# A change to a kernel

A Trainium2 kernel in raw Bass. Each change is traced through the code before it is run; then its result is given, and at the end why.

## The inputs

From the reference program:

~~~python
kernel_name = 'mk_vit_tower_d1_tok_img768_r4_f9647e'
~~~

The reference program's inputs, by name, type and shape:

~~~text
x: float32 [16, 3, 96, 96]
L0_tok_conv_w: float32 [192, 3, 16, 16]
L0_tok_conv_b: float32 [192]
L0_tok_pos_table: float32 [1024, 192]
L0_attn_norm1_w: float32 [192]
L0_attn_in_proj_W: float32 [192, 1025]
L0_attn_conv_w: float32 [640, 4]
L0_attn_conv_b: float32 [640]
L0_attn_dt_bias: float32 [1]
L0_attn_A_log: float32 [1]
L0_attn_D: float32 [1]
L0_attn_ssm_norm_w: float32 [384]
L0_attn_out_proj_W: float32 [384, 192]
L0_attn_norm2_w: float32 [192]
L0_attn_mlp_W1: float32 [192, 768]
L0_attn_mlp_W2: float32 [768, 192]
L0_ffn_Wg: float32 [192, 8]
L0_ffn_W1: float32 [8, 192, 384]
L0_ffn_b1: float32 [8, 384]
L0_ffn_W2: float32 [8, 384, 192]
L0_ffn_b2: float32 [8, 192]
~~~

## The kernel

This version passes the check below. Parts that the changes do not touch are left out, as marked.

~~~python
from contextlib import ExitStack
import concourse.bass as bass
from concourse import mybir
ALU = mybir.AluOpType
ACT = mybir.ActivationFunctionType
AX = mybir.AxisListType
F32 = mybir.dt.float32
F32R = mybir.dt.float32r
BF16 = mybir.dt.bfloat16
U32 = mybir.dt.uint32
P = 128
IMAGES, LENGTH = 16, 36
T = IMAGES * LENGTH
# ... lines 14 to 16 left out
INNER = 384
IC = INNER // P
STATE = 128
TAPS = 4
# ... lines 21 to 24 left out
FC = FF // P
EXPERTS = 8
HID = 384
HC = HID // P
EPS = 1e-5
TILES = [(k * P, min(P, T - k * P)) for k in range((T + P - 1) // P)]
NT = len(TILES)
HALF_TILES = [range(0, 2), range(2, NT)]
HALVES = [(0, 2 * P), (2 * P, T - 2 * P)]
NORM_TILES = [range(0, 2), range(2, NT - 1), range(NT - 1, NT)]
SHORT = TILES[-1][1]
PER = 3
GROUP = PER * LENGTH
GROUPS = [(g * GROUP, min(GROUP, T - g * GROUP)) for g in range((T + GROUP - 1) // GROUP)]
NG = len(GROUPS)
FULL = T // GROUP
LAST = T - FULL * GROUP
LAST_ORDER = [0, 1, 2, 4, 3]
WIDE = 96
EARLY = P * 2 // LENGTH * LENGTH
PARTS = [(0, EARLY), (EARLY, T - EARLY)]
B_, C_, X0 = 0, 1, 2
CONV_SRC = [3, 4, 0, 1, 2]
# ... lines 48 to 57 stand in the diff
A_COLS = 2 * P + D
B_COLS = T - 2 * P
HIDDEN_PAST = -1000.0
V_CONVW = 0
V_CONVB = V_CONVW + NQ * TAPS
V_N1A = V_CONVB + NQ
V_N1C = V_N1A + 1
V_N2A = V_N1C + 1
V_N2C = V_N2A + 1
V_SSM = V_N2C + 1
V_DTB = V_SSM + IC
V_ALOG = V_DTB + 1
V_D = V_ALOG + 1
V_WGA = V_D + 1
V_WGC = V_WGA + EXPERTS
V_BIAS = V_WGC + EXPERTS
V_ALL = V_BIAS + D
EXPERT_W1 = 2 * HID
EXPERT_W2 = HC * D
SPREAD = 32 + EXPERTS
THIRD = 96
STACK = THIRD + EXPERTS
WHOLE = 72
def build(nc, patches_a, patches_b, position, vectors, in_x, in_z, out_proj, mlp1, mlp2, first, second, b2,
          out):
    with ExitStack() as ctx:
        def sb(name, shape, dt=F32):
            return ctx.enter_context(nc.sbuf_tensor(name, shape, dt))
        def sem(name):
            return ctx.enter_context(nc.semaphore(name))
        bank = [ctx.enter_context(nc.psum_tensor(f"bank{i}", [P, 512], F32)) for i in range(8)]
        TILE_BANK = bank[0:5]
        WORK = bank[5:8]
        TURN = [(bank[0][:, 0:256], bank[1][0:REST, 0:256]), (bank[0][:, 0:384], bank[2][0:REST, 0:384])] + \
            2 * [(bank[0][:, 0:256], bank[1][0:REST, 0:256]), (bank[2][:, 0:384], bank[3][0:REST, 0:384])]
# ... lines 93 to 101 stand in the diff
            return first_bank[0:GROUP, n * GROUP:n * GROUP + m] if n < 4 else \
                second_bank[0:GROUP, (n - 4) * GROUP:(n - 4) * GROUP + m]
        def scan_pair(n, m, first_bank, second_bank):
            return first_bank[0:m, n * GROUP:n * GROUP + m] if n < 4 else \
                second_bank[0:m, (n - 4) * GROUP:(n - 4) * GROUP + m]
        pt_flat = sb("pt", [P, PATCH_CHUNKS * (T + D)])
        pt_a = pt_flat[:, 0:PATCH_CHUNKS * A_COLS].rearrange("p (c n) -> p c n", c=PATCH_CHUNKS)
        pt_b = pt_flat[:, PATCH_CHUNKS * A_COLS:].rearrange("p (c n) -> p c n", c=PATCH_CHUNKS)
        pos = sb("pos", [P, NT, D])
        vec = sb("vec", [P, V_ALL])
        w_in = sb("w_in", [P, 2, PROJ])
        w_out = sb("w_out", [P, IC, D])
        w_m1 = sb("w_m1", [P, 2, FF])
        w_m2 = sb("w_m2", [P, FC, D])
        w_e1 = [sb(f"w_e1{s}", [P, EXPERT_W1 + HC]) for s in range(2)]
        w_e2 = [sb(f"w_e2{s}", [P, HC, D]) for s in range(2)]
        b2_sb = sb("b2_sb", [STACK, D])
        in_h = sb("in_h", [P, 2, PROJ], F32R)
        in_l = sb("in_l", [P, 2, PROJ], F32R)
        w_dt = sb("w_dt", [P, 2, 2], F32R)
        out_w = sb("out_w", [P, IC, D])
# ... lines 123 to 132 left out
        after = sb("after", [GROUP, GROUP])
# ... lines 134 to 155 left out
        xraw = sb("xraw", [P, NQ, T])
        hid = sb("hid", [P, FC, T])
        conv = hid[:, 0:NQ, :]
        diag = hid[:, NQ, 0:TAPS * P].rearrange("p (k n) -> p k n", k=TAPS)
# ... lines 160 to 166 left out
        dtv = sb("dtv", [GROUP, NG])
        dt_abs = sb("dt_abs", [GROUP, NG])
        dt_exp = sb("dt_exp", [GROUP, NG])
        dt_ln = sb("dt_ln", [GROUP, NG])
        dt_pos = sb("dt_pos", [GROUP, NG])
        dt = sb("dt", [GROUP, NG])
        exp_a = sb("exp_a", [GROUP, 1])
        da_after, decay, mix = (
            t[0:GROUP, :, :].rearrange("p k n -> p (k n)")[:, 0:NG * GROUP].rearrange("p (g n) -> p g n", g=NG)
            for t in (rows, res, acc))
        xt = xraw[0:GROUP, :, :].rearrange("p q t -> p (q t)")[:, 0:NG * INNER].rearrange(
            "p (g c) -> p g c", g=NG)
# ... lines 179 to 207 left out
        past_short, past_mix = sem("past_short"), sem("past_mix")
# ... lines 209 to 222 left out
        proj_done, based, proj_used = sem("proj_done"), sem("based"), sem("proj_used")
        dtc_done, dt_in, dt_soft, da_ready = sem("dtc_done"), sem("dt_in"), sem("dt_soft"), sem("da_ready")
        a_ready, seg_done, exp_done = sem("a_ready"), sem("seg_done"), sem("exp_done")
        tapped, pool_conv, z_used = sem("tapped"), sem("pool_conv"), sem("z_used")
        diag_ready, diag_done, diag_used = sem("diag_ready"), sem("diag_done"), sem("diag_used")
        silu_done = sem("silu_done")
        g_done, mix_raw, mix_done = sem("g_done"), sem("mix_raw"), sem("mix_done")
        xt_done, xt_even, xt_odd = sem("xt_done"), sem("xt_even"), sem("xt_odd")
# ... lines 231 to 248 left out
        MLP_UPS = 2 * FC
        UPS = 2 * HC
        LAG = 2
# ... lines 252 to 266 left out
        def _(sp):
# ... lines 268 to 282 left out
            for e in range(2):
                sp.dma_start(w_e1[e][:, :], first[e]).then_inc(ld_e1[e], 16)
                sp.dma_start(w_e2[e][:, :, :], second[e]).then_inc(ld_e2[e], 16)
            sp.wait_ge(up_used, MLP_UPS + UPS + HC)
            sp.dma_start(w_e1[0][:, :], first[2]).then_inc(ld_e1[0], 16)
# ... lines 288 to 296 left out
            sp.wait_ge(up_used, MLP_UPS + 2 * UPS)
            sp.dma_start(w_e1[1][:, :], first[3]).then_inc(ld_e1[1], 16)
# ... lines 299 to 303 left out
            with sp.Fori(0, PERIODS // 2 - 1) as i:
                for s in range(2):
                    sp.wait_ge(up_used, i * (2 * UPS) + (MLP_UPS + (s + 3) * UPS))
                    sp.dma_start(w_e1[s][:, :], first[bass.ds(i * 2 + (s + 4), 1), :, :].rearrange(
# ... lines 308 to 318 left out
        def _(pool):
            own = [0]
            def link(ins):
                own[0] += 1
                ins.then_inc(pool_own, 1)
                pool.wait_ge(pool_own, own[0])
            g = nc.gpsimd
            def power(t, a, b):
                g.tensor_tensor(t[:, a:b], t[:, a:b], minus_half[:, 0:b - a], ALU.pow).then_inc(power_done, 1)
            link(g.memset(ident[:, :], 0.0))
            g.affine_select(out=ident[:, :], in_=ident[:, :], compare_op=ALU.not_equal, fill=1.0, base=0,
                            pattern=[[-1, P]], channel_multiplier=1).then_inc(consts, 1)
            g.memset(ones[:, :], 1.0).then_inc(consts, 1)
            g.memset(minus_half[:, :], -0.5).then_inc(consts, 1)
            for m, low, high in ((upto, (0, 0), (0, 1)), (after, (-1, -1), (LENGTH - 1, 0))):
                v = m[:, :].rearrange("r (j c) -> r j c", j=PER)
                link(g.memset(m[:, :], 1.0))
                link(g.affine_select(out=v, in_=v, compare_op=ALU.is_ge, fill=0.0, base=low[0],
                                     pattern=[[-LENGTH, PER], [low[1], LENGTH]], channel_multiplier=1))
                g.affine_select(out=v, in_=v, compare_op=ALU.is_ge, fill=0.0, base=high[0],
                                pattern=[[LENGTH, PER], [high[1], LENGTH]],
                                channel_multiplier=-1).then_inc(consts, 1)
            g.iota(column[:, :], pattern=[[1, EXPERTS]], base=0, channel_multiplier=0,
# ... lines 342 to 347 stand in the diff
            link(g.affine_select(out=picked[:, :], in_=picked[:, :], compare_op=ALU.not_equal, fill=1.0, base=-1,
                                 pattern=[[0, P]], channel_multiplier=1))
            link(g.affine_select(out=picked[:, :], in_=picked[:, :], compare_op=ALU.not_equal, fill=1.0, base=-33,
                                 pattern=[[0, P]], channel_multiplier=1))
            g.tensor_scalar(pick[:, :], picked[:, :], 1.0, 0.0, ALU.mult, ALU.add).then_inc(pick_ready, 1)
            pool.wait_ge(consts, 6)
            g.tensor_scalar(ident_mask[:, :], ident[0:GROUP, 0:GROUP], 1.0, 0.0, ALU.mult, ALU.add)\
                .then_inc(mask_ready, 1)
            g.tensor_scalar(past[:, :], upto[:, :], -HIDDEN_PAST, HIDDEN_PAST, ALU.mult, ALU.add)\
                .then_inc(mask_ready, 1)
            def biased(a, b):
                part = pos[:, a:b, :]
                g.tensor_tensor(part, part, vec[:, V_BIAS:V_ALL].rearrange("p (a d) -> p a d", a=1).broadcast_to(
                    [P, b - a, D]), ALU.add).then_inc(pos_biased, 1)
            pool.wait_ge(ld_vec, 16)
            pool.wait_ge(ld_pos, 16)
            biased(0, 2)
            g.tensor_scalar(skip[:, :], ident[0:GROUP, 0:GROUP], vec[0:GROUP, V_D:V_D + 1], 0.0, ALU.mult,
                            ALU.add).then_inc(skip_ready, 1)
            pool.wait_ge(a_ready, 1)
# ... lines 368 to 371 left out
            pool.wait_ge(ld_pos_rest, 16)
            pool.wait_ge(in_lo, 2)
            for k in HALF_TILES[1]:
                biased(k, k + 1)
            pool.wait_ge(base_ready, 2)
            power(ustd, 2, NT)
            link(g.tensor_scalar(rstd[:, :], mv[:, :, 1], 1.0, EPS, ALU.mult, ALU.add))
            power(rstd, 0, NT)
            def pool_taps(item):
                t0, m = PARTS[CONV_ITEMS[item][1]]
                cv = conv[:, POOLED, t0:t0 + m].rearrange("p (i l) -> p i l", l=LENGTH)
                pool.wait_ge(based, item + 1)
                for k in range(1, TAPS):
                    xv = xraw[:, k, t0:t0 + m].rearrange("p (i l) -> p i l", l=LENGTH)
                    ins = g.tensor_tensor(cv[:, :, k:], xv[:, :, 0:LENGTH - k], cv[:, :, k:], ALU.add)
                    if k < TAPS - 1:
                        link(ins)
                    else:
                        ins.then_inc(pool_conv, 1)
            for j in range(2):
# ... lines 392 to 406 stand in the diff
                    .then_inc(mix_done, 1)
            pool.wait_ge(m1_hi, 1)
            g.tensor_tensor(m1_l[:, 0, :], w_m1[:, 0, :], m1_h[:, 0, :].bitcast(F32), ALU.subtract)\
                .then_inc(m1_lo, 1)
            def mlp_factors(n):
                tiles = HALF_TILES[n]
                pool.wait_ge(ss4_done, tiles.stop)
                t = ss4[:, tiles.start:tiles.stop]
                link(g.tensor_scalar(t, t, 1.0 / D, EPS, ALU.mult, ALU.add))
                power(ss4, tiles.start, tiles.stop)
            pool.wait_ge(ss3_base, 1)
            power(ss3, 0, 2)
            mlp_factors(0)
            pool.wait_ge(ss3_most, 1)
            pool.wait_ge(ss3_base, 2)
            power(ss3, 2, NT)
            pool.wait_ge(m2_hi, 1)
            g.tensor_tensor(m2[:, :, 1, :], w_m2[:, :, :], m2[:, :, 0, :].bitcast(F32), ALU.subtract)\
                .then_inc(m2_lo, 1)
            mlp_factors(1)
# ... lines 427 to 443 left out
        def _(act):
# ... lines 445 to 454 left out
            for k in range(TAPS):
                w = V_CONVW + CONV_SRC[DIAGONAL] * TAPS + TAPS - 1 - k
                a.activation(diag[:, k, :], ident[:, :], ACT.Copy, scale=vec[:, w:w + 1]).then_inc(diag_ready, 1)
            act.wait_ge(ld_in, 16)
            for c0, c1 in IN_COLUMNS:
                a.copy(in_h[:, :, c0:c1], w_in[:, :, c0:c1]).then_inc(in_hi, 1)
            def turn_high(n):
                t0, m = HALVES[n % 2]
                srcA, srcB = (src[:, 0:m] for src in TURN[n])
                act.wait_ge(turned, n + 1)
                if n < 4:
                    scaleA, scaleB = norm_scale(n)
                    a.activation(xa_h[:, t0:t0 + m], srcA, ACT.Copy, scale=scaleA).then_inc(turned_hi, 1)
                    a.activation(xc[0:REST, t0:t0 + m], srcB, ACT.Copy, scale=scaleB).then_inc(turned_hi, 1)
                else:
                    a.copy(xa_h[:, t0:t0 + m], srcA).then_inc(turned_hi, 1)
                    a.copy(xc[0:REST, t0:t0 + m], srcB).then_inc(turned_hi, 1)
            def take_conv(n):
                q, h = CONV_ITEMS[n]
                t0, m = PARTS[h]
                src = bank[CONV_BANK[n]][:, 0:m]
                w = V_CONVW + CONV_SRC[q] * TAPS + TAPS - 1
                b = V_CONVB + CONV_SRC[q]
                act.wait_ge(proj_done, n + 1)
# ... lines 479 to 485 stand in the diff
                             bias=vec[:, b:b + 1]).then_inc(based, 1)
            def take_gate(n):
                j, h = GATE_ITEMS[n]
                t0, m = PARTS[h]
                act.wait_ge(proj_done, len(CONV_ITEMS) + n + 1)
                a.activation(zs[:, j, t0:t0 + m], GATE_BANK[n][:, 0:m], ACT.Silu).then_inc(z_used, 1)
            def take_diagonal():
                q, h = CONV_ITEMS[DIAGONAL_ITEM]
                t0, m = PARTS[h]
                b = V_CONVB + CONV_SRC[q]
                act.wait_ge(diag_done, 1)
                a.activation(conv[:, q, t0:t0 + m], bank[CONV_BANK[DIAGONAL_ITEM]][:, 0:m], ACT.Identity,
                             bias=vec[:, b:b + 1]).then_inc(diag_used, 1)
            def silu(q, done, count):
                act.wait_ge(done, count)
                a.activation(conv[:, q, :], conv[:, q, :], ACT.Silu).then_inc(silu_done, 1)
            def scale_out(c):
                a.activation(out_w[:, c, :], w_out[:, c, :], ACT.Copy,
                             scale=vec[:, V_SSM + c:V_SSM + c + 1]).then_inc(out_scaled, 1)
            turn_high(0)
# ... lines 506 to 514 left out
            scale_out(0)
            scale_out(1)
            take_diagonal()
            take_conv(5)
            scale_out(2)
            act.wait_ge(dt_in, 2)
            link(a.activation(dt_abs[:, :], dtv[:, :], ACT.Abs, bias=vec[0:GROUP, V_DTB:V_DTB + 1]))
            link(a.activation(dt_exp[:, :], dt_abs[:, :], ACT.Exp, scale=-1.0))
            a.activation(dt_ln[:, :], dt_exp[:, :], ACT.Ln, bias=1.0).then_inc(dt_soft, 1)
            for n in range(6, 10):
                take_conv(n)
            act.wait_ge(seg_done, 1)
            a.activation(decay[:, 0:4, :].rearrange("p g t -> p (g t)"), SEG[0][0:GROUP, 0:4 * GROUP],
                         ACT.Exp).then_inc(exp_done, 1)
            act.wait_ge(seg_done, 2)
            a.activation(decay[:, 4, :], SEG[1][0:GROUP, 0:GROUP], ACT.Exp).then_inc(exp_done, 1)
            a.activation(decay[0:LAST, FULL, 0:LAST], SEG[1][0:LAST, GROUP:GROUP + LAST], ACT.Exp)\
                .then_inc(exp_done, 1)
            a.preload_act_table_set("silu_and_others")
            silu(B_, proj_used, 4)
            silu(C_, proj_used, 5)
# ... lines 536 to 542 stand in the diff
                m = GROUPS[n][1]
                act.wait_ge(xt_done, n + 1)
                a.copy(xt[0:m, n, :], XT[n % 4][0:m, 0:INNER]).then_inc(xt_even, 1)
                if n == 0:
                    take_gate(2)
                    take_gate(3)
                elif n == 2:
                    take_gate(4)
                else:
                    take_gate(5)
            def output_square(n):
                t0, m = GROUPS[n]
                act.wait_ge(yz_done, n + 1)
                a.activation(yz2[:, :, t0:t0 + m], yz[:, :, t0:t0 + m], ACT.Square).then_inc(yz_sq, 1)
            def stream_squares(k):
                m = TILES[k][1]
                act.wait_ge(res_done, k + 1)
                if k:
                    act.wait_ge(ss4_done, k)
                a.activation(squares[0:m, :], res[0:m, k, :], ACT.Square, accum_out=ss4[0:m, k:k + 1])\
                    .then_inc(ss4_done, 1)
# ... lines 564 to 574 left out
            for n in range(NG - 1):
                output_square(n)
            a.preload_act_table_set("gelu_and_others")
            output_square(NG - 1)
# ... lines 579 to 604 left out
            for n in range(FC, MLP_UPS):
                gelu(work(n), n - FC, 1, n + 1, 0.0)
                mlp_high(n)
            def expert_gelu(s, j, ups):
                h, c = divmod(j, HC)
                gelu(work(j), s * HC + c, h, ups, w_e1[s][:, EXPERT_W1 + c:EXPERT_W1 + c + 1])
            def expert_high(s, j, before):
                h, c = divmod(j, HC)
                t0, m = HALVES[h]
                if isinstance(before, int) and before == 0:
                    act.wait_ge(up_used, MLP_UPS + j + 1 if h == 0 else MLP_UPS + UPS + j - HC + 1)
                else:
                    act.wait_ge(scaled, before + (j + 1 - UPS))
                a.copy(hid_h[:, s * HC + c, t0:t0 + m], hid[:, s * HC + c, t0:t0 + m]).then_inc(hid_hi, 1)
            turn_high(4)
            for j in range(2 * HC):
                expert_gelu(j // HC, j % HC, MLP_UPS + j + 1)
                if j == HC - 1:
                    turn_high(5)
            expert_high(0, 0, 0)
            act.wait_ge(gate_done, 1)
            for (t0, m), bk in zip(HALVES, (bank[1], bank[4])):
                a.copy(scoreT[:, t0:t0 + m], bk[0:2 * EXPERTS, 0:m]).then_inc(gate_read, 1)
            expert_high(0, 1, 0)
            expert_gelu(0, HC, MLP_UPS + UPS + 1)
            expert_high(0, 2, 0)
            expert_gelu(0, HC + 1, MLP_UPS + UPS + 2)
            act.wait_ge(gap_done, 1)
            a.activation(th[:, :], gap[:, :], ACT.Tanh, scale=0.5).then_inc(th_done, 1)
            expert_gelu(0, HC + 2, MLP_UPS + UPS + 3)
            for j in range(HC):
                expert_gelu(1, HC + j, MLP_UPS + UPS + HC + j + 1)
                expert_high(0, HC + j, 0)
            act.wait_ge(cwT_done, 1)
            for t0, t1, bk in GATE_T:
                a.copy(cwT[:, t0:t1], bk[0:EXPERTS, 0:t1 - t0]).then_inc(cwT_copy, 1)
            act.wait_ge(zeroed, 1)
            act.wait_ge(cwT_copy, 2)
            a.copy(cs[0:EXPERTS, :], cwT).then_inc(cwT_hi, 1)
            high1(0, 32)
            expert_high(1, 0, UPS)
# ... lines 646 to 664 stand in the diff
            expert(1, (EXPERTS - 1) * UPS, None, 16 * (EXPERTS // 2))
        @block.vector
        def _(dve):
            v = nc.vector
            own = [0]
            def step(ins):
                own[0] += 1
                ins.then_inc(dve_own, 1)
            def link(ins):
                step(ins)
                dve.wait_ge(dve_own, own[0])
            for small in (mv, rstd, ustd, ss3, ss4, dtv, gs):
                step(v.memset(small[:], 1.0))
            dve.wait_ge(ld_vec, 16)
            wg = vec[:, V_WGA:V_BIAS].rearrange("p (a e) -> p a e", a=2)
            link(v.tensor_copy(wg_both[:, :, 0:EXPERTS], wg))
            v.tensor_tensor(wg_both[:, :, EXPERTS:], wg, wg_both[:, :, 0:EXPERTS].bitcast(F32), ALU.subtract)\
                .then_inc(wg_ready, 1)
            def in_low(j):
                dve.wait_ge(in_hi, j + 1)
                c0, c1 = IN_COLUMNS[j]
# ... lines 686 to 726 left out
            def tap(item, k):
# ... lines 728 to 730 left out
                xv = bank[CONV_BANK[item]][:, 0:m].rearrange("p (i l) -> p i l", l=LENGTH)
                w = V_CONVW + CONV_SRC[q] * TAPS + TAPS - 1 - k
                if k == 1:
                    dve.wait_ge(based, item + 1)
# ... lines 735 to 738 left out
                if k < TAPS - 1:
# ... lines 740 to 742 left out
                else:
                    ins.then_inc(proj_used, 1)
            tap_count = [0] * (len(CONV_ITEMS) + 1)
            def tap_pair(pair, ks):
                for k in ks:
                    for item in pair:
                        tap(item, k)
# ... lines 750 to 770 left out
            embed_rows(1, HALF_TILES[1])
            tap_pair((0, 1, 2), (2,))
            turn_low(1)
            tap(0, 3)
            tap(1, 3)
            dve.wait_ge(dtc_done, 1)
            v.tensor_reduce(dtv[:, 0:FULL], DT_COL[0:GROUP, 0:FULL, :], AX.X, ALU.add).then_inc(dt_in, 1)
            v.tensor_reduce(dtv[0:LAST, FULL:NG], DT_COL[0:LAST, FULL:NG, :], AX.X, ALU.add).then_inc(dt_in, 1)
            tap(2, 3)
            dve.wait_ge(dt_in, 2)
            step(v.tensor_scalar(dt_pos[:, :], dtv[:, :], vec[0:GROUP, V_DTB:V_DTB + 1], 0.0, ALU.add, ALU.max))
            pos_at = own[0]
            tap(5, 1)
            dve.wait_ge(dve_own, pos_at)
            dve.wait_ge(dt_soft, 1)
            link(v.tensor_tensor(dt[:, :], dt_pos[:, :], dt_ln[:, :], ALU.add))
            dve.wait_ge(after_ready, 1)
            v.tensor_tensor(da_after[:, :, :],
                            after_a[:, :].rearrange("p (a n) -> p a n", a=1).broadcast_to([GROUP, NG, GROUP]),
                            dt[:, :].rearrange("p (g a) -> p g a", a=1).broadcast_to([GROUP, NG, GROUP]),
                            ALU.mult).then_inc(da_ready, 1)
# ... lines 792 to 798 stand in the diff
                v.scalar_tensor_tensor(mix[0:m, n, 0:m], scan_pair(n, m, G[0], G[1]), dt[0:m, n:n + 1],
                                       decay[0:m, n, 0:m], ALU.mult, ALU.mult).then_inc(mix_raw, 1)
            for n in range(1, NG, 2):
                m = GROUPS[n][1]
                dve.wait_ge(xt_done, n + 1)
                v.tensor_copy(xt[0:m, n, :], XT[n % 4][0:m, 0:INNER]).then_inc(xt_odd, 1)
            def residual(k):
                m = TILES[k][1]
                dve.wait_ge(power_done, POW_3[0 if k in HALF_TILES[0] else 1])
                dve.wait_ge(xln_done, k + 1)
                dve.wait_ge(out_done, k + 1)
                v.scalar_tensor_tensor(res[0:m, k, :], TILE_BANK[k][0:m, 0:D], ss3[0:m, k:k + 1],
                                       xln[0:m, k, :], ALU.mult, ALU.add).then_inc(res_done, 1)
            def mlp_rows(n):
                dve.wait_ge(power_done, POW_4[n])
                for k in HALF_TILES[n]:
                    m = TILES[k][1]
                    v.tensor_scalar(rows[0:m, k, :], res[0:m, k, :], ss4[0:m, k:k + 1], None, ALU.mult)\
                        .then_inc(rows_done, 1)
            def scan_output(n):
                t0, m = GROUPS[n]
# ... lines 820 to 829 left out
            for n in range(NG - 1):
# ... lines 831 to 834 left out
            scan_output(NG - 1)
# ... lines 836 to 922 left out
            def weigh(e, s, j, before):
# ... lines 924 to 927 left out
                elif e == 1:
# ... lines 929 to 931 left out
                dve.wait_ge(up_used, before + (MLP_UPS + j + 1))
                v.tensor_tensor(hid[:, s * HC + c, t0:t0 + m], hid[:, s * HC + c, t0:t0 + m], weight,
                                ALU.mult).then_inc(scaled, 1)
            def expert_low(s, j, before):
# ... lines 936 to 938 left out
                dve.wait_ge(hid_hi, before + (j + 1))
# ... lines 940 to 946 left out
            score = bank[0][:, 0:NT * WHOLE].rearrange("p (k x) -> p k x", k=NT)[:, :, 0:2 * EXPERTS]\
# ... lines 948 to 1004 left out
            def expert(e, s, before, next1, own2, early1=False):
                for j in range(UPS + LAG):
                    if j < UPS:
                        weigh(e, s, j, before)
                    if early1 and j == LAG:
                        low1(1 - s, next1)
                    if j >= LAG:
                        expert_low(s, j - LAG, before)
                    if j == 3 and next1 is not None and not early1:
                        low1(1 - s, next1)
                    if j == 5:
                        low2(s, own2)
            dve.wait_ge(ld_cb2, 16)
            expert(2, 0, 2 * UPS, w1_at(3), w2_at(2), early1=True)
            dve.wait_ge(ld_cb3, 16)
            dve.wait_ge(ld_cb, 16 * (EXPERTS - 4))
            with dve.Fori(0, PERIODS // 2 - 1) as i:
                for s in range(2):
                    expert(i * 2 + (s + 3), 1 - s, i * (2 * UPS) + (s + 3) * UPS, i * 4 + (2 * s + 8),
                           i * 4 + (2 * s + 9))
            expert(EXPERTS - 1, 1, (EXPERTS - 1) * UPS, None, w2_at(EXPERTS - 1))
# ... lines 1026 to 1036 left out
        def _(pe):
# ... lines 1038 to 1040 left out
            for n in range(REHEARSALS):
                mm(bank[7][:, :], rehearse[:, 0:P], rehearse, start=True, stop=True)
# ... lines 1043 to 1063 left out
                    pe.wait_ge(ld_early[c // 2], 16)
                patch(c, 0)
                patch(c, 1)
            for k in (2, 3):
                for c in range(PATCH_CHUNKS):
                    if k == 2 and c % 3 == 0:
                        pe.wait_ge(ld_late[c // 3], 16)
                    patch(c, k)
            pe.wait_ge(consts, 6)
            turn(0)
            for c in range(PATCH_CHUNKS):
                patch(c, 4)
            def product192(dst, w_h, w_l, c0, n, t0, m):
                wah, wch = w_h[:, 0, c0:c0 + n], w_h[:, 1, c0:c0 + n]
                wal, wcl = w_l[:, 0, c0:c0 + n], w_l[:, 1, c0:c0 + n]
                mm(dst, wah, xa_h[:, t0:t0 + m], start=True, stop=False)
                mm(dst, wah, xa_l[:, t0:t0 + m], start=False, stop=False)
                mm(dst, wal, xa_h[:, t0:t0 + m], start=False, stop=False)
                mm(dst, wch, xc[:, t0:t0 + m], start=False, stop=False)
                return mm(dst, wcl, xc[:, t0:t0 + m], start=False, stop=True)
            def first_item(n):
# ... lines 1085 to 1091 stand in the diff
                pe.wait_ge(turned_lo, 3)
                mm(dst, in_h[:, 0, c0:c0 + P], xa_l[:, t0:t0 + m], start=False, stop=False)
                pe.wait_ge(turned_lo, 4)
                mm(dst, in_h[:, 1, c0:c0 + P], xc[:, t0:t0 + m], start=False, stop=False)
                mm(dst, in_l[:, 1, c0:c0 + P], xc[:, t0:t0 + m], start=False, stop=True).then_inc(proj_done, 1)
            def diagonal(item):
                t0, m = PARTS[CONV_ITEMS[item][1]]
                pe.wait_ge(diag_ready, TAPS)
                pe.wait_ge(based, item + 1)
                dst = bank[CONV_BANK[item]][:, 0:m].rearrange("p (i l) -> p i l", l=LENGTH)
                x = xraw[:, 0, t0:t0 + m].rearrange("p (i l) -> p i l", l=LENGTH)
                for k in range(TAPS):
                    ins = mm(dst[:, :, k:], diag[:, k, :], x[:, :, 0:LENGTH - k], start=(k == 0),
                             stop=(k == TAPS - 1))
                ins.then_inc(diag_done, 1)
            def conv_item(n):
                q, h = CONV_ITEMS[n]
# ... lines 1109 to 1127 stand in the diff
                t0, m = GROUPS[n]
                dst = DT_COL[0:m, n, :]
                mm(dst, xa_h[:, t0:t0 + m], w_dt[:, 0, :], start=True, stop=False)
                mm(dst, xa_l[:, t0:t0 + m], w_dt[:, 0, :], start=False, stop=False)
                return mm(dst, xc[:, t0:t0 + m], w_dt[:, 1, :], start=False, stop=True)
            def first_pair():
                t0, m = PARTS[0]
                pair = [(bank[CONV_BANK[n]][:, 0:m], slice(P * n, P * (n + 1))) for n in range(2)]
                pe.wait_ge(in_lo, 1)
                pe.wait_ge(turned_hi, 1)
                for dst, cols in pair:
                    mm(dst, in_h[:, 0, cols], xa_h[:, t0:t0 + m], start=True, stop=False)
                    mm(dst, in_l[:, 0, cols], xa_h[:, t0:t0 + m], start=False, stop=False)
                pe.wait_ge(turned_lo, 1)
                for dst, cols in pair:
                    mm(dst, in_h[:, 0, cols], xa_l[:, t0:t0 + m], start=False, stop=False)
                pe.wait_ge(turned_lo, 2)
                for dst, cols in pair:
                    mm(dst, in_h[:, 1, cols], xc[:, t0:t0 + m], start=False, stop=False)
                    mm(dst, in_l[:, 1, cols], xc[:, t0:t0 + m], start=False, stop=True).then_inc(proj_done, 1)
            first_pair()
# ... lines 1149 to 1158 left out
            first_item(5)
            for n in range(2, NG):
                ins = dt_column(n)
            ins.then_inc(dtc_done, 1)
            for n in range(6, 10):
                conv_item(n)
            pe.wait_ge(dt_in, 2)
            pe.wait_ge(mask_ready, 2)
            mask = past[:, :].rearrange("r (a c) -> r a c", a=1)
            mm(SEG[0][0:GROUP, 0:4 * GROUP], ident_mask[:, :], mask.broadcast_to([GROUP, 4, GROUP]),
               start=True, stop=False)
            mm(SEG[1][0:GROUP, 0:2 * GROUP], ident_mask[:, :], mask.broadcast_to([GROUP, 2, GROUP]),
               start=True, stop=False)
            pe.wait_ge(da_ready, 1)
            for n in (0, 1, 2, 3, FULL, FULL - 1):
                m = GROUPS[n][1]
                ins = mm(scan_columns(n, m, SEG[0], SEG[1]), da_after[:, n, :], upto[:, 0:m],
                         start=False, stop=(n in (3, FULL - 1)))
                if n in (3, FULL - 1):
                    ins.then_inc(seg_done, 1)
            pe.wait_ge(in_z_lo, 2)
# ... lines 1180 to 1186 stand in the diff
                ins = mm(scan_columns(n, m, G[0], G[1]), columns_b[:, t0:t0 + GROUP], conv[:, C_, t0:t0 + m],
                         start=True, stop=True)
                if n in (3, NG - 1):
# ... lines 1190 to 1200 stand in the diff
                    if n == 0:
                        pe.wait_ge(silu_done, 2 + c + 1)
                    ins = turn_to(XT[n % 4][0:m, c * P:(c + 1) * P], conv[:, X0 + c, t0:t0 + m], ident[:, :])
                ins.then_inc(xt_done, 1)
                if n == 3:
                    gate_item(5)
            def mixed(n):
                t0, m = GROUPS[n]
                pe.wait_ge(xt_odd if n % 2 else xt_even, n // 2 + 1)
                pe.wait_ge(mix_done, n + 1)
                if n < 3:
                    pe.wait_ge(z_used, n + 3)
                if n >= 3:
                    pe.wait_ge(yz_done, n - 2)
                for c in range(IC):
                    ins = mm(work(n)[:, c * m:(c + 1) * m], xt[:, n, c * P:(c + 1) * P],
                             mix[:, n, 0:m], start=True, stop=True)
                ins.then_inc(y_done, 1)
            def square_sum(k):
                t0, m = TILES[k]
                pe.wait_ge(yz_sq, covering(k))
                for c in range(IC):
                    ins = mm(SUMS[0:m, k, :], yz2[:, c, t0:t0 + m], ones[:, :], start=(c == 0),
                             stop=(c == IC - 1))
                return ins
            def output(k):
                t0, m = TILES[k]
                pe.wait_ge(yz_done, covering(k))
                for c in range(IC):
                    ins = mm(TILE_BANK[k][0:m, 0:D], yz[:, c, t0:t0 + m], out_w[:, c, :], start=(c == 0),
                             stop=(c == IC - 1))
# ... lines 1232 to 1238 stand in the diff
            pe.wait_ge(z_used, len(GATE_ITEMS))
            pe.wait_ge(xt_even, NG // 2)
            pe.wait_ge(xt_odd, NG // 2)
            pe.wait_ge(mix_raw, NG)
            pe.wait_ge(out_scaled, IC)
            output(0)
            output(1)
            pe.wait_ge(ss3_base, 1)
            square_sum(2)
            square_sum(3)
            square_sum(4).then_inc(ss3_sum, 1)
            output(2)
            turn(2)
            output(3)
            pe.wait_ge(ss3_base, 2)
            output(4)
            def down_packed(w, chunks, chunk0, start, stop):
                dst = TILE_BANK[NT - 1][0:2 * SHORT, 0:2 * D]
                for c in range(chunks):
                    ins = mm(dst, last_both[:, chunk0 + c, :], w[:, c, :, :].rearrange("p a n -> p (a n)"),
                             start=start and c == 0, stop=stop and c == chunks - 1)
# ... lines 1260 to 1297 left out
            pe.wait_ge(m2_lo, 1)
            for k in HALF_TILES[0]:
                mlp_down(k)
            pe.wait_ge(turned_lo, 8)
            for n in range(FC, MLP_UPS):
                mlp_up(n)
            mlp_down(2)
            turn(4)
            mlp_down(3)
            pe.wait_ge(last_split, 1)
            down_single(NT - 1, m2, FC, 0).then_inc(mlp_done, 1)
            def gate(h, bk):
                t0, m = HALVES[h]
                dst = bk[0:2 * EXPERTS, 0:m]
                mm(dst, wg_both[:, 0, :], xa_h[:, t0:t0 + m], start=True, stop=False)
                mm(dst, wg_both[:, 0, :], xa_l[:, t0:t0 + m], start=False, stop=False)
                return mm(dst, wg_both[:, 1, :], xc[:, t0:t0 + m], start=False, stop=True)
            def up(s, j, before):
                h, c = divmod(j, HC)
                t0, m = HALVES[h]
                pe.wait_ge(up_used, before + (MLP_UPS + j - 2))
# ... lines 1319 to 1325 stand in the diff
            pe.wait_ge(ex_lo, w1_at(1))
            up(1, 0, HC)
# ... lines 1328 to 1333 stand in the diff
            pe.wait_ge(gate_read, 2)
            for k, (t0, m) in enumerate(TILES):
                ins = turn_to(bank[0][0:m, k * WHOLE:(k + 1) * WHOLE], score_rows[:, t0:t0 + m],
                              ident[0:WHOLE, 0:WHOLE])
            ins.then_inc(score_done, 1)
            for j in range(HC + 1, UPS):
                up(0, j, HC)
            for j in range(HC, UPS):
                up(1, j, UPS)
            pe.wait_ge(cw_done, 1)
            for k, (t0, m) in enumerate(TILES):
                at, _, bk = GATE_T[t0 // 512]
                ins = turn_to(bk[0:EXPERTS, t0 - at:t0 - at + P], cw[:, k, :], ident[:, :])
            ins.then_inc(cwT_done, 1)
            def up_all(s, before, split):
                pe.wait_ge(ex_lo, split)
                for j in range(UPS):
                    up(s, j, before)
            def weight1():
                pe.wait_ge(up_used, MLP_UPS + 2 * UPS)
                pe.wait_ge(pick_ready, 1)
# ... lines 1355 to 1358 left out
            def down_all(s, before, split, lasts, start=False, stop=False, done=None):
                pe.wait_ge(ex_lo, split)
                for k in LAST_ORDER if stop and not start else range(NT):
                    if k in (0, HALF_TILES[1].start):
                        pe.wait_ge(hid_split, before + (MLP_UPS + (HC if k == 0 else UPS)))
                    if start and done is None:
                        pe.wait_ge(y0_used, k + 1)
                    elif start and k == 3:
# ... lines 1367 to 1369 left out
                    if done is y0_done:
                        ins = down_single(k, e2[s], HC, s * HC)
                    elif k == NT - 1:
# ... lines 1373 to 1375 left out
                    if done is not None:
# ... lines 1377 to 1404 left out
def kernel(**inputs):
# ... lines 1406 to 1422 left out
    vectors = np.concatenate([
        np.reshape(x["L0_attn_conv_w"], (NQ, P, TAPS)).transpose(1, 0, 2).reshape(P, NQ * TAPS),
# ... lines 1425 to 1430 left out
    first = np.stack([np.concatenate([
# ... lines 1432 to 1437 left out
    arrays = {
# ... lines 1439 to 1447 left out
        "first": first,
# ... lines 1449 to 1460 left out
~~~

## The check

Each version is built for the chip and then run in the instruction-level simulator with its race detector on. The run must end, and the outputs must be finite and agree with the reference within bounds. A version can fail by a data race, a semaphore race, a deadlock, NaN or inf, wrong values, a read of memory that it has not written, or a refusal by the build. The simulator fills memory that was never written with NaN and refuses most reads of bytes that still belong to an earlier tile.

## Change 1, to the kernel above

~~~diff
--- before.py
+++ after.py
@@ -48,10 +48,10 @@
 NQ = len(CONV_SRC)
 POOLED = NQ - 1
 CONV_ITEMS = [(0, 0), (1, 0), (2, 0), (3, 0), (4, 0), (0, 1), (1, 1), (2, 1), (4, 1), (3, 1)]
-CONV_BANK = [5, 6, 7, 1, 3, 3, 5, 6, 0, 7]
+CONV_BANK = [5, 6, 7, 1, 3, 3, 5, 6, 1, 7]
 DIAGONAL = 3
 DIAGONAL_ITEM = 3
-POOLED_ITEMS = [4, 8]
+POOLED_ITEM = 4
 IN_COLUMNS = [(0, 2 * P), (2 * P, PROJ_X)]
 GATE_ITEMS = [(j, h) for h in range(2) for j in range(IC)]
 REHEARSALS = 8
@@ -93,9 +93,9 @@
         DT_COL = bank[4][:, 0:2 * NG].rearrange("p (g a) -> p g a", a=2)
         SUMS = bank[4][:, 0:NT * WIDE].rearrange("p (k n) -> p k n", k=NT)
         SEG = [bank[4], bank[2]]
-        G = [bank[3], bank[1]]
+        G = [bank[3], bank[4]]
         GATE_BANK = [bank[0], bank[2], bank[5], bank[6], bank[7], bank[2]]
-        XT = [bank[4], bank[3], bank[1], bank[0]]
+        XT = [bank[1], bank[0], bank[3], bank[4]]
         WEIGHT1 = [bank[6], bank[7]]
         GATE_T = [(0, 512, bank[3]), (512, T, bank[4])]
         def scan_columns(n, m, first_bank, second_bank):
@@ -342,6 +342,7 @@
                    allow_small_or_imprecise_dtypes=True).then_inc(consts, 1)
             g.memset(rows[:, NT - 1, :], 0.0).then_inc(past_short, 1)
             g.memset(mix[:, FULL, 0:LAST], 0.0).then_inc(past_mix, 1)
+            g.memset(xt[:, FULL, :], 0.0).then_inc(past_mix, 1)
             g.memset(cs[:, :].bitcast(F32), 0.0).then_inc(zeroed, 1)
             g.memset(b2s[:, :].bitcast(F32), 0.0).then_inc(b2_zeroed, 1)
             link(g.memset(picked[:, :], 0.0))
@@ -392,15 +393,13 @@
                 pool.wait_ge(in_z_hi, j + 1)
                 g.tensor_tensor(in_l[:, j, PROJ_X:PROJ], w_in[:, j, PROJ_X:PROJ],
                                 in_h[:, j, PROJ_X:PROJ].bitcast(F32), ALU.subtract).then_inc(in_z_lo, 1)
-            pool_taps(POOLED_ITEMS[0])
+            pool_taps(POOLED_ITEM)
             pool.wait_ge(power_done, POW_X + 1)
             pool.wait_ge(h0_done, NT)
             for k in range(NT):
                 m = TILES[k][1]
                 g.tensor_scalar(xln[0:m, k, :], h0[0:m, k, :], mv[0:m, k, 0:1], rstd[0:m, k:k + 1],
                                 ALU.subtract, ALU.mult).then_inc(xln_done, 1)
-            pool.wait_ge(da_ready, 1)
-            pool_taps(POOLED_ITEMS[1])
             for n, (t0, m) in enumerate(GROUPS):
                 pool.wait_ge(mix_raw, n + 1)
                 g.tensor_tensor(mix[0:m, n, 0:m], mix[0:m, n, 0:m], skip[0:m, 0:m], ALU.add)\
@@ -479,7 +478,7 @@
                 if n == DIAGONAL_ITEM:
                     a.copy(xraw[:, 0, t0:t0 + m], src).then_inc(based, 1)
                     return
-                if q == POOLED:
+                if n == POOLED_ITEM:
                     for k in range(1, TAPS):
                         a.activation(xraw[:, k, t0:t0 + m], src, ACT.Copy, scale=vec[:, w - k:w - k + 1])
                 a.activation(conv[:, q, t0:t0 + m], src, ACT.Identity, scale=vec[:, w:w + 1],
@@ -536,7 +535,8 @@
             silu(X0, proj_used, 6)
             act.wait_ge(diag_used, 1)
             silu(DIAGONAL, proj_used, 7)
-            silu(X0 + 2, pool_conv, 2)
+            act.wait_ge(pool_conv, 1)
+            silu(X0 + 2, proj_used, 8)
             take_gate(0)
             take_gate(1)
             for n in range(0, NG, 2):
@@ -646,19 +646,20 @@
             expert_high(1, 1, UPS)
             expert_high(1, 2, UPS)
             high2(1, 16)
-            for j in range(HC, UPS):
-                expert_high(1, j, UPS)
-            def expert(s, before, loads1, loads2, lag=LAG):
-                for j in range(UPS + lag):
+            for j in range(HC):
+                expert_gelu(0, j, 2 * UPS + (MLP_UPS + j + 1))
+                expert_high(1, HC + j, UPS)
+            def expert(s, before, loads1, loads2, lag=LAG, first=0):
+                for j in range(first, UPS + lag):
                     if j < UPS:
                         expert_gelu(s, j, before + (MLP_UPS + j + 1))
                     if j >= lag:
                         expert_high(s, j - lag, before)
-                    if j == 2 and loads1 is not None:
+                    if j == max(first, 2) and loads1 is not None:
                         high1(1 - s, loads1)
                     if j == 4:
                         high2(s, loads2)
-            expert(0, 2 * UPS, 32, 32, UPS - 1)
+            expert(0, 2 * UPS, 32, 32, UPS - 1, HC)
             with act.Fori(0, PERIODS // 2 - 1) as i:
                 for s in range(2):
                     expert(1 - s, i * (2 * UPS) + (s + 3) * UPS, i * 16 + 48, i * 16 + (32 if s == 0 else 48))
@@ -792,7 +793,8 @@
             tap(6, 1)
             tap_pair((5, 6), (2, 3))
             tap_pair((7, 9), range(1, TAPS))
-            dve.wait_ge(past_mix, 1)
+            tap_pair((8,), range(1, TAPS))
+            dve.wait_ge(past_mix, 2)
             for n, (t0, m) in enumerate(GROUPS):
                 dve.wait_ge(g_done, 1 if n < 4 else 2)
                 dve.wait_ge(exp_done, 1 if n < 4 else n - 2)
@@ -1085,7 +1087,7 @@
                 q, h = CONV_ITEMS[n]
                 t0, m = PARTS[h]
                 c0, dst = P * q, bank[CONV_BANK[n]][:, 0:m]
-                pe.wait_ge(based, POOLED_ITEMS[0] + 1)
+                pe.wait_ge(based, POOLED_ITEM + 1)
                 pe.wait_ge(turned_hi, 3)
                 mm(dst, in_h[:, 0, c0:c0 + P], xa_h[:, t0:t0 + m], start=True, stop=False)
                 mm(dst, in_l[:, 0, c0:c0 + P], xa_h[:, t0:t0 + m], start=False, stop=False)
@@ -1109,19 +1111,19 @@
                 t0, m = PARTS[h]
                 if n in (6, 7):
                     pe.wait_ge(proj_used, n - 5)
+                if n == 8:
+                    pe.wait_ge(diag_used, 1)
                 if n == 9:
                     pe.wait_ge(proj_used, 3)
                 product192(bank[CONV_BANK[n]][:, 0:m], in_h, in_l, P * q, P, t0, m).then_inc(proj_done, 1)
             def gate_item(n):
                 j, h = GATE_ITEMS[n]
                 t0, m = PARTS[h]
-                if n == 0:
-                    pe.wait_ge(based, POOLED_ITEMS[1] + 1)
-                elif n == 1:
+                if n == 1:
                     pe.wait_ge(exp_done, 3)
-                elif n < 5:
+                elif 1 < n < 5:
                     pe.wait_ge(proj_used, n + 3)
-                else:
+                elif n == 5:
                     pe.wait_ge(z_used, 2)
                 product192(GATE_BANK[n][:, 0:m], in_h, in_l, PROJ_X + P * j, P, t0, m).then_inc(proj_done, 1)
             def dt_column(n):
@@ -1180,7 +1182,7 @@
             for n in range(5):
                 gate_item(n)
             pe.wait_ge(based, len(CONV_ITEMS))
-            pe.wait_ge(diag_used, 1)
+            pe.wait_ge(exp_done, 1)
             pe.wait_ge(silu_done, 2)
             columns_b = hid[:, :, :].rearrange("p c t -> p (c t)")[:, B_ * T:B_ * T + NG * GROUP]
             for n, (t0, m) in enumerate(GROUPS):
@@ -1190,11 +1192,11 @@
                     ins.then_inc(g_done, 1)
             for n, (t0, m) in enumerate(GROUPS):
                 if n == 0:
-                    pe.wait_ge(exp_done, 1)
-                elif n in (1, 2):
-                    pe.wait_ge(mix_raw, 4 if n == 1 else NG)
-                elif n == 3:
+                    pe.wait_ge(proj_used, 8)
+                elif n == 1:
                     pe.wait_ge(z_used, 1)
+                elif n < 4:
+                    pe.wait_ge(mix_raw, 4 if n == 2 else NG)
                 else:
                     pe.wait_ge(xt_odd if n % 2 else xt_even, 1)
                 for c in range(IC):
@@ -1232,7 +1234,7 @@
                 ins.then_inc(out_done, 1)
             for n in range(NG - 1):
                 mixed(n)
-            pe.wait_ge(xt_even, NG // 2)
+            pe.wait_ge(xt_odd, 2)
             square_sum(0)
             square_sum(1).then_inc(ss3_sum, 1)
             mixed(5)
@@ -1319,7 +1321,6 @@
                 product192(work(j)[:, 0:m], e1_h[s], e1_l[s], c * P, P, t0, m).then_inc(up_done, 1)
             pe.wait_ge(wg_ready, 1)
             pe.wait_ge(turned_lo, 10)
-            gate(0, bank[1])
             pe.wait_ge(ex_lo, w1_at(0))
             for j in range(HC):
                 up(0, j, 0)
@@ -1328,6 +1329,7 @@
             turn(5)
             for j in range(1, HC):
                 up(1, j, HC)
+            gate(0, bank[1])
             pe.wait_ge(turned_lo, 12)
             gate(1, bank[4]).then_inc(gate_done, 1)
             up(0, HC, HC)
~~~

### Trace

1. Hunks in order.
 - Constants: item 8 moves from bank 0 to bank 1; only item 4 stays pooled.
 - Banks: `G[1]` goes 1→4; `XT` becomes banks 1, 0, 3, 4.
 - Pool: new memset of `xt[:, FULL, :]` on `past_mix`; second `pool_taps` and its `da_ready` wait go.
 - ACT: `take_conv(8)` no longer fills `xraw`; the last silu waits `pool_conv` 1 and `proj_used` 8; three gelus of the third expert interleave with `expert_high(1, 3..5)`; `expert` gains `first`.
 - DVE: taps of item 8; `past_mix` wait 2.
 - PE: waits of `first_item`, `conv_item`, `gate_item`, G and XT; `xt_odd` 2 before `square_sum(0)`; `gate(0, bank[1])` later.

2. Item 8 in bank 1. Could it overwrite the diagonal's data? Item 3 is copied to `xraw[:, 0]`, `diagonal` rewrites bank 1 after `based` 4, and `take_diagonal` reads it with `diag_used`. `conv_item(8)` waits `diag_used` 1. That wait cannot starve: `take_diagonal` precedes `dt_soft` on ACT, and no `diagonal` call is printed between `first_item(5)` and the SEG block, which needs `da_ready`. The call therefore lies in the left-out lines before. Closed.

3. Counts of `proj_used`. `tap(0,3)`, `tap(1,3)`, `tap(2,3)` give 1, 2, 3; pair (5,6) gives 4, 5; pair (7,9) gives 6, 7; item 8 gives 8. The tap for k=1 waits `based` 9, which `take_conv(8)` provides after its Identity write. The chain between k=1, 2, 3 of one item lies in left-out lines of `tap`; `tap(item, k)` is generic in item. Silus: q=0 needs items 0 and 5 (4), q=1 needs 5, q=2 needs 6, q=3 needs 7 with `diag_used`, q=4 needs 8 with `pool_conv` 1. All match.

4. Removed second `pool_taps`. Who now fills rows past `LAST` in `xt[:, 5, :]`? `mixed(5)` reads all 108 rows of `xt[:, 5]` against `mix[:, 5, 0:36]`. `xt[5]` is flat columns 1920..2303 of `xraw`, that is `xraw[:, 3, 192:576]`. Item 4 writes `xraw[:, 3, 0:252]`, flat 1728..1979. Columns 1980..2303 were formerly item 8's; the new memset fills them. Rows 36..107 thus hold finite numbers, multiplied by the zeros that the older memset puts in `mix`. No NaN arises.

5. The memset overlaps item 4's ACT write at flat 1920..1979. Is that ordered? `consts` 6 is reached before the memset, so it does not order them. Item 4 needs normalised rows of tiles 0 and 1, and the power of those tiles is issued on Pool; the printed `power(ustd, 2, NT)` is the second half and stands after the memset, the first half lies in left-out lines after `a_ready`, also after it. The Trainium skill's GPSIMD page says each core starts instruction N+1 when its share of N is finished, so a later all-partition instruction's completion covers the memset. If the write order were reversed the taps would be damaged, but the dependency through the norm closes it. The exact norm wait is unprinted.

6. Other xt overwrites of pooled data: DVE's `xt[1]` at flat 384..767 touches `xraw[:, 1, 0:192]`. It waits `xt_done` 2, hence `silu_done` 5, hence `pool_conv` 1. ACT's `xt[2]` and `xt[4]` follow its own `pool_conv` wait, and DVE's `xt[3]` waits `xt_done` 4. `xt[5]` follows `past_mix` 2. Pool's dropped `da_ready` wait: the following `mix_raw` 1 comes from DVE after `da_ready`.

7. Gate items. `gate_item(0)` writes bank 0 with no wait. Last contents there: `TURN[1]`, A part. PE waited `turned_hi` 3 and `turned_lo` 3 in `first_item(5)`, so both readers finished. Gate 1, bank 2: `exp_done` 3. Gates 2, 3, 4 wait 5, 6, 7 for items 6, 7, 9 in banks 5, 6, 7. Gate 5, bank 2: `z_used` 2. The new `elif` ranges give exactly these.

8. G. `G[0]` bank 3: item 5's taps are 4, covered by gate 2's wait of 5. `G[1]` bank 4: SEG[0] read, `exp_done` 1. Groups 4 and 5 land at columns 0..107 and 108..143, inside the bank.

9. XT by hand: n=0 bank 1, waits `proj_used` 8, last reader of item 8. n=1 bank 0, `z_used` 1, gate 0 read. n=2 bank 3, `mix_raw` 4, groups 0..3 read. n=3 bank 4, `mix_raw` 6. n=4 bank 1, `xt_even` 1, which is n=0. n=5 bank 0, `xt_odd` 1, which is n=1. Every reuse has its reader.

10. Could this cycle? DVE reaches `proj_used` 8 without G. ACT then runs silu and `take_gate(0)`, whose product is already issued. DVE's mix needs `g_done`, `exp_done` and `past_mix` 2, whose memsets stand early on Pool. `take_gate(5)` follows `xt_even` of n=4, while gate 5 is issued at n=3. No cycle.

11. Bank 4 for SUMS: last holder XT n=3, copied by DVE as the second odd one; `xt_odd` 2 is exact. `output(0)` bank 0 and `output(1)` bank 1 wait `xt_odd` 3 and `xt_even` 3. `output(4)` waits `ss3_base` 2.

12. `gate(0, bank[1])` now follows `up(1, 2, HC)`. It reads half 0 of `xa_h`, `xa_l`, `xc`; `turn(5)` feeds half 1 only. `gate_done` is still incremented by the later `gate(1)`, and `gate_read` 2 follows. ACT before its `gate_done` wait needs gelus up to MLP_UPS+6 and `expert_high(0,0,0)`, all fed by earlier ups. Closed.

13. ACT expert order. New: gelu(0,0), high(1,3), gelu(0,1), high(1,4), gelu(0,2), high(1,5), then `expert` from j=3. Gelus 0..5 and highs keep their own orders; `high1(1, 32)` fires at j=3, `high2(0, 32)` at j=4, once each. Does gelu(0,0) wait on something that needs high(1,3)? It waits `up_done` 2*UPS+MLP_UPS+1. The up needs the split weights and `up_used`; the two ups after it also need the WEIGHT1 banks 6, 7 freed by weigh of expert 1. weigh(5) of expert 1 needs no high(1,·). A deadlock would follow if PE ran expert 1's second-half down before the third expert's ups; that order is in left-out lines. Nothing printed shows it.

14. Overwrite of `hid[:, 0..2]` half 0 by those gelus: expert 0's lows on DVE wait for high(0,·) by `hid_hi`, and precede the `scaled` increments already awaited by high(1,2) if DVE keeps expert order. Its lines are left out.

15. Weighing: bank reassignments and the xt fill all close. The riskiest new access is the early gelu of the third expert, closed by its `up_done` wait and by high(1,2)'s `scaled` wait. The next is the memset over `xraw`, closed by Pool's queue order and the norm dependency. The forecast is that the version passes; the remaining risk is a hang or race in the expert pipeline.

Verdict before the run: it passes the check (chance of passing: 80 in 100).

### Result

The version passed the check.

## Why change 1 passed

A near version read memory that it had not written, or went out of bounds:

~~~text
RuntimeError: Attempt to read data for sbuf tensor xraw (id: 58) accessed memory that's partially uninitialized
~~~

From that version to this one:

~~~diff
--- before.py
+++ after.py
@@ -343,4 +343,5 @@
             g.memset(rows[:, NT - 1, :], 0.0).then_inc(past_short, 1)
             g.memset(mix[:, FULL, 0:LAST], 0.0).then_inc(past_mix, 1)
+            g.memset(xt[:, FULL, :], 0.0).then_inc(past_mix, 1)
             g.memset(cs[:, :].bitcast(F32), 0.0).then_inc(zeroed, 1)
             g.memset(b2s[:, :].bitcast(F32), 0.0).then_inc(b2_zeroed, 1)
@@ -794,5 +795,5 @@
             tap_pair((7, 9), range(1, TAPS))
             tap_pair((8,), range(1, TAPS))
-            dve.wait_ge(past_mix, 1)
+            dve.wait_ge(past_mix, 2)
             for n, (t0, m) in enumerate(GROUPS):
                 dve.wait_ge(g_done, 1 if n < 4 else 2)
~~~

The weakest place is the last group's `xt`. `mixed(5)` contracts all 108 rows of `xt[:, 5, :]` with `mix[:, n, 0:m]`, but the copy `v.tensor_copy(xt[0:m, n, :], ...)` fills only 36 rows. The code makes `xt` a view of `xraw`: group 5 is flat columns 1920 to 2303, that is `xraw[:, 3, 192:576]`. Item 4 still writes `xraw[:, 3, 0:252]`, flat 1728 to 1979. Item 8 used to write the remaining 1980 to 2303; with `if n == POOLED_ITEM:` it no longer does.

The message says a read of `xraw` was "partially uninitialized". It does not name the instruction; `mixed(5)` is the only printed reader of flat 1980 to 2303, with rows 36 to 107 there unwritten. The zeros in `mix` give no cover, since the check refuses the read itself. `g.memset(xt[:, FULL, :], 0.0)` writes these bytes. `dve.wait_ge(past_mix, 2)` orders that memset before DVE's group 5 copy, and `mixed(5)` follows through `xt_odd`.

Item 8's move to bank 1 holds by `pe.wait_ge(diag_used, 1)`, and its reuse as `XT[0]` by `pe.wait_ge(proj_used, 8)`.

On a chip. No chip run of this version is shown, and a pass in the simulator leaves that open.

The trace in hindsight. Step 4 decided it: it asked who fills the rows past `LAST`, found columns 1980 to 2303 bereft of item 8's writes, and named the memset. The near run confirms that need. Step 5 inferred the first `power` on `ustd` from left-out Pool lines; its link from that instruction's completion to the memset is also inference from the GPSIMD page. Step 2 placed the `diagonal` call in left-out lines, and steps 13 and 14 rested on unprinted PE and DVE order for the first experts. The pass settles these doubts for the simulator: no hang or reported race there.

To carry over. When a change drops writes to a buffer that a later view aliases, compute the view's flat range and check that every row a padded matmul reads is still written, even where the other operand is zero.
